# Startup order of constant and gate loads, activation-table warm-up, and the weight absolute-sum moved from the Vector to the Scalar engine in phase A

A Trainium2 kernel in raw Bass, reviewed for correctness before it was run.

## The reference

~~~python
import numpy as np
import jax
import jax.numpy as jnp
def _softmax(x, axis=-1):
    return jax.nn.softmax(x, axis=axis)
def _gelu(x):
    return jax.nn.gelu(x, approximate=True)
def _silu(x):
    return jax.nn.silu(x)
def _sigmoid(x):
    return jax.nn.sigmoid(x)
def _layernorm(x, axis=-1, eps=1e-05):
    m = jnp.mean(x, axis=axis, keepdims=True)
    v = jnp.var(x, axis=axis, keepdims=True)
    return (x - m) / jnp.sqrt(v + eps)
def _scatter_add(tgt, idx, src, axis=0):
    return tgt.at[idx].add(src)
def _segment_sum(src, seg, n):
    return jax.ops.segment_sum(src, seg, n)
kernel_name = 'mk_flamingo_gated_d1_seqx_r2_73ea10'
def setup_inputs(seed: int=0):
    np.random.seed(seed)
    _w = jnp.asarray
    def _rec_inputs():
        import jax
        import jax.numpy as jnp
        _rk = jax.random.key(seed)
        x = 2.818e-05 + 1 * jax.random.normal(jax.random.fold_in(_rk, 1), (4, 1024, 512), jnp.float32)
        _lenS = 1024 - jax.random.randint(jax.random.fold_in(_rk, 7), (4,), 0, max(1, 1024 // 4) + 1, jnp.int32)
        _lenS2 = 1024 - jax.random.randint(jax.random.fold_in(_rk, 8), (4,), 0, max(1, 1024 // 4) + 1, jnp.int32)
        _ctx_2048P = jax.random.normal(jax.random.fold_in(_rk, 11), (4, 16, 1024), jnp.float32)
        _ctx_2048c = jax.random.dirichlet(jax.random.fold_in(_rk, 511), 0.3 * jnp.ones((16,), jnp.float32), (4, 1024))
        _ctx_2048t = jnp.einsum('bsk,bkd->bsd', _ctx_2048c, _ctx_2048P)
        _ctx_2048t = _ctx_2048t * jax.lax.rsqrt(jnp.mean(jnp.square(_ctx_2048t)) + 1e-12) * 0.953939
        ctx_2048 = -0.000125008 + 0.999885 * (_ctx_2048t + 0.3 * jax.random.normal(jax.random.fold_in(_rk, 611), (4, 1024, 1024), jnp.float32))
        _validS = jnp.arange(1024)[None, :] < _lenS[:, None]
        _validS2 = jnp.arange(1024)[None, :] < _lenS2[:, None]
        _causal = jnp.tril(jnp.ones((1024, 1024), dtype=bool))
        mask_BxS2_fk1 = jnp.where(jnp.broadcast_to(_validS2[:, :], (4, 1024)), 1.0, 0.0).astype(jnp.float32)
        _g = jax.random.normal(jax.random.fold_in(_rk, 9001), (2, 1), jnp.float32)
        _g = jnp.sign(_g) * jnp.maximum(jnp.abs(_g), 1.0) + (_g == 0) * 1.0
        g_xattn = _g[0]
        g_ffn = _g[1]
        return (x, ctx_2048, mask_BxS2_fk1, g_xattn, g_ffn)
    x, ctx_2048, mask_BxS2_fk1, g_xattn, g_ffn = _rec_inputs()
    def _L0_xattn_setup():
        import jax, jax.numpy as jnp
        import numpy as np
        B, S, T = (32, 256, 256)
        SRC_SIZE, TGT_SIZE, OUT_SIZE, NUM_HEAD = (1024, 512, 512, 8)
        HEAD_DIM = OUT_SIZE // NUM_HEAD
        key = jax.random.key(seed)
        ks = jax.random.split(key, 12)
        src = jax.random.normal(ks[0], (B, S, SRC_SIZE), dtype=jnp.float32)
        tgt = jax.random.normal(ks[1], (B, T, TGT_SIZE), dtype=jnp.float32)
        src_mask = (jax.random.uniform(ks[2], (B, S)) > 0.3).astype(jnp.float32)
        src_mask = src_mask.at[:, 0].set(1.0)
        tgt_mask = (jax.random.uniform(ks[3], (B, T)) > 0.3).astype(jnp.float32)
        tgt_mask = tgt_mask.at[:, 0].set(1.0)
        def lin(k, out_f, in_f):
            return jax.random.normal(k, (out_f, in_f), dtype=jnp.float32) / np.sqrt(in_f)
        W_src = lin(ks[4], 2 * OUT_SIZE, SRC_SIZE)
        b_src = jnp.zeros((2 * OUT_SIZE,), jnp.float32)
        W_tgt = lin(ks[5], OUT_SIZE, TGT_SIZE)
        b_tgt = jnp.zeros((OUT_SIZE,), jnp.float32)
        W_out = lin(ks[6], OUT_SIZE, OUT_SIZE + TGT_SIZE)
        b_out = jnp.zeros((OUT_SIZE,), jnp.float32)
        return {'src': src, 'tgt': tgt, 'src_mask': src_mask, 'tgt_mask': tgt_mask, 'W_src': W_src, 'b_src': b_src, 'W_tgt': W_tgt, 'b_tgt': b_tgt, 'W_out': W_out, 'b_out': b_out}
    _L0_xattn_all = _L0_xattn_setup()
    _L0_xattn_in = {k: v for k, v in _L0_xattn_all.items() if k in ('W_src', 'b_src', 'W_tgt', 'b_tgt', 'W_out', 'b_out')}
    del _L0_xattn_all
    def _L0_ffn_setup():
        import jax, jax.numpy as jnp
        import numpy as np
        B, S, D_MODEL, D_HIDDEN = (4, 1024, 512, 2048)
        def act_quant(x):
            scale = 127.0 / jnp.clip(jnp.max(jnp.abs(x), axis=-1, keepdims=True), 1e-05)
            return jnp.clip(jnp.round(x * scale), -128, 127) / scale
        def weight_quant(w):
            scale = 1.0 / jnp.clip(jnp.mean(jnp.abs(w)), 1e-05)
            return jnp.clip(jnp.round(w * scale), -1, 1) / scale
        def bit_linear(x, w):
            xq = x + jax.lax.stop_gradient(act_quant(x) - x)
            wq = w + jax.lax.stop_gradient(weight_quant(w) - w)
            return jnp.einsum('bsd,hd->bsh', xq, wq)
        def depthwise_conv1d(x_bcl, w, b):
            y = jax.lax.conv_general_dilated(x_bcl, w, window_strides=(1,), padding=[(1, 1)], dimension_numbers=('NCH', 'OIH', 'NCH'), feature_group_count=x_bcl.shape[1])
            return y + b[None, :, None]
        key = jax.random.key(seed)
        ks = jax.random.split(key, 5)
        lim1 = 1.0 / np.sqrt(D_MODEL)
        lim2 = 1.0 / np.sqrt(D_HIDDEN)
        limc = 1.0 / np.sqrt(3.0)
        return {'x': jax.random.normal(ks[0], (B, S, D_MODEL), dtype=jnp.float32), 'w1': jax.random.uniform(ks[1], (D_HIDDEN, D_MODEL), jnp.float32, -lim1, lim1), 'conv_w': jax.random.uniform(ks[2], (D_HIDDEN, 1, 3), jnp.float32, -limc, limc), 'conv_b': jax.random.uniform(ks[3], (D_HIDDEN,), jnp.float32, -limc, limc), 'w2': jax.random.uniform(ks[4], (D_MODEL, D_HIDDEN), jnp.float32, -lim2, lim2)}
    _L0_ffn_all = _L0_ffn_setup()
    _L0_ffn_in = {k: v for k, v in _L0_ffn_all.items() if k in ('w1', 'conv_w', 'conv_b', 'w2')}
    del _L0_ffn_all
    return {'x': x, 'ctx_2048': ctx_2048, 'mask_BxS2_fk1': mask_BxS2_fk1, 'g_xattn': g_xattn, 'g_ffn': g_ffn, 'L0_xattn_W_src': _L0_xattn_in['W_src'], 'L0_xattn_b_src': _L0_xattn_in['b_src'], 'L0_xattn_W_tgt': _L0_xattn_in['W_tgt'], 'L0_xattn_b_tgt': _L0_xattn_in['b_tgt'], 'L0_xattn_W_out': _L0_xattn_in['W_out'], 'L0_xattn_b_out': _L0_xattn_in['b_out'], 'L0_ffn_w1': _L0_ffn_in['w1'], 'L0_ffn_conv_w': _L0_ffn_in['conv_w'], 'L0_ffn_conv_b': _L0_ffn_in['conv_b'], 'L0_ffn_w2': _L0_ffn_in['w2']}
def reference(x, ctx_2048, mask_BxS2_fk1, g_xattn, g_ffn, L0_xattn_W_src, L0_xattn_b_src, L0_xattn_W_tgt, L0_xattn_b_tgt, L0_xattn_W_out, L0_xattn_b_out, L0_ffn_w1, L0_ffn_conv_w, L0_ffn_conv_b, L0_ffn_w2):
    import jax
    import jax.numpy as jnp
    def _L0_xattn_ref(src, tgt, src_mask, tgt_mask, W_src, b_src, W_tgt, b_tgt, W_out, b_out):
        import jax, jax.numpy as jnp
        import numpy as np
        B, S, T = (32, 256, 256)
        SRC_SIZE, TGT_SIZE, OUT_SIZE, NUM_HEAD = (1024, 512, 512, 8)
        HEAD_DIM = OUT_SIZE // NUM_HEAD
        b, s, _ = src.shape
        t = tgt.shape[1]
        src_trans = jnp.einsum('bsf,of->bso', src, W_src) + b_src
        tgt_trans = jnp.einsum('btf,of->bto', tgt, W_tgt) + b_tgt
        src_trans = src_trans * src_mask[:, :, None]
        tgt_trans = tgt_trans * tgt_mask[:, :, None]
        src_key, src_val = jnp.split(src_trans, 2, axis=2)
        k = src_key.reshape(b, s, NUM_HEAD, HEAD_DIM)
        v = src_val.reshape(b, s, NUM_HEAD, HEAD_DIM)
        q = tgt_trans.reshape(b, t, NUM_HEAD, HEAD_DIM)
        scores = jnp.einsum('bthd,bshd->bhts', q, k) / np.sqrt(HEAD_DIM)
        scores = jnp.where(src_mask[:, None, None, :] == 0, -jnp.inf, scores)
        attn = jax.nn.softmax(scores, axis=-1)
        tgt_update = jnp.einsum('bhts,bshd->bthd', attn, v).reshape(b, t, OUT_SIZE)
        cat_tgt = jnp.concatenate([tgt, tgt_update], axis=2)
        return jnp.einsum('btf,of->bto', cat_tgt, W_out) + b_out
    def _L0_ffn_ref(x, w1, conv_w, conv_b, w2):
        import jax, jax.numpy as jnp
        import numpy as np
        B, S, D_MODEL, D_HIDDEN = (4, 1024, 512, 2048)
        def act_quant(x):
            scale = 127.0 / jnp.clip(jnp.max(jnp.abs(x), axis=-1, keepdims=True), 1e-05)
            return jnp.clip(jnp.round(x * scale), -128, 127) / scale
        def weight_quant(w):
            scale = 1.0 / jnp.clip(jnp.mean(jnp.abs(w)), 1e-05)
            return jnp.clip(jnp.round(w * scale), -1, 1) / scale
        def bit_linear(x, w):
            xq = x + jax.lax.stop_gradient(act_quant(x) - x)
            wq = w + jax.lax.stop_gradient(weight_quant(w) - w)
            return jnp.einsum('bsd,hd->bsh', xq, wq)
        def depthwise_conv1d(x_bcl, w, b):
            y = jax.lax.conv_general_dilated(x_bcl, w, window_strides=(1,), padding=[(1, 1)], dimension_numbers=('NCH', 'OIH', 'NCH'), feature_group_count=x_bcl.shape[1])
            return y + b[None, :, None]
        h = bit_linear(x, w1)
        h = depthwise_conv1d(h.transpose(0, 2, 1), conv_w, conv_b)
        h = h.transpose(0, 2, 1)
        h = jax.nn.silu(h)
        return bit_linear(h, w2)
    x = x + jnp.tanh(g_xattn[0]) * _L0_xattn_ref(ctx_2048, _layernorm(x, axis=-1), mask_BxS2_fk1, mask_BxS2_fk1, L0_xattn_W_src, L0_xattn_b_src, L0_xattn_W_tgt, L0_xattn_b_tgt, L0_xattn_W_out, L0_xattn_b_out)
    x = x + jnp.tanh(g_ffn[0]) * _L0_ffn_ref(_layernorm(x, axis=-1), L0_ffn_w1, L0_ffn_conv_w, L0_ffn_conv_b, L0_ffn_w2)
    return x
_drawn_inputs = setup_inputs
def setup_inputs(seed=0):
    import zlib
    import numpy as np
    out = dict(_drawn_inputs(seed))
    spreads = {'L0_xattn_b_src': (0.0, 0.1), 'L0_xattn_b_tgt': (0.0, 0.8), 'L0_xattn_b_out': (0.0, 0.1)}
    factors = {}
    for name, (base, spread) in spreads.items():
        noise = np.random.default_rng([zlib.crc32(name.encode()), seed]).standard_normal(out[name].shape)
        drawn = base * np.exp(spread * noise) if base else spread * noise
        out[name] = jnp.asarray(drawn.astype(out[name].dtype))
    for name, factor in factors.items():
        out[name] = (out[name] * factor).astype(out[name].dtype)
    return out
~~~

## The kernel before

This version passed the check below.

Parts that the change does not touch are left out, as marked.

~~~python
from contextlib import ExitStack
import concourse.bass as bass
from concourse import mybir
F32 = mybir.dt.float32
F32R = mybir.dt.float32r
BF16 = mybir.dt.bfloat16
ALU = mybir.AluOpType
ACT = mybir.ActivationFunctionType
AX = mybir.AxisListType
P = 128
B, S, D, SRC = 4, 1024, 512, 1024
H, HD = 8, 64
HID = 2048
NT = S // P
KD, KS, KH = D // P, SRC // P, HID // P
CH = 512
NCH = B * S // CH
CT = CH // P
PAIRS = H // 2
MAGIC = 12582912.0
MASKED = -(2.0 ** 120)
LN_EPS = 1e-5
ds = bass.ds
NP = 6
def flamingo_gated_block(nc, x, ctxT, mask, mask_cols, g_x, g_f, wsT, bk_cols, b_v, wtT, bq_cols, woT, b_out,
                         w1T, conv_w, conv_b, w2T, ident_d, sum_d, ones_d, out):
    kd = nc.dram_tensor("k_split", (B * PAIRS, 2, P, S), F32).ap()
    qd = nc.dram_tensor("q_split", (B * PAIRS, 2, P, S), F32).ap()
    vd = nc.dram_tensor("v_full", (B * S, D), F32).ap()
    md = nc.dram_tensor("row_max", (B * PAIRS, 16, 2, P), F32).ap()
    base_d = nc.dram_tensor("base", (B * S, D), F32).ap()
    x2_d = nc.dram_tensor("x2", (B * S, D), F32).ap()
    xi_d = nc.dram_tensor("x_int", (B * S, D), BF16).ap()
    w1q_d = nc.dram_tensor("w1_ternary", (D, HID), BF16).ap()
    w2q_d = nc.dram_tensor("w2_ternary", (HID, D), BF16).ap()
    with ExitStack() as ctx:
# ... lines 37 to 44 left out
        def sem(name):
            return ctx.enter_context(nc.semaphore(name))
        ps = ctx.enter_context(nc.psum_tensor("ps", [P, 8, 512], F32))
# ... lines 48 to 66 left out
        PERSIST = used["at"]
        wsh = sb("wsh", [P, KS, 2 * D], F32R)
        wsl = sb("wsl", [P, KS, 2 * D], F32R)
        WSTAGE = used["at"]
# ... lines 71 to 76 left out
        TOP_AB = used["at"]
# ... lines 78 to 89 left out
        TOP_A = used["at"]
        CRAW = (229344 - 4 * KS * CH) // 32 * 32
# ... lines 92 to 96 left out
        CHL = used["at"]
        chl = sb("chl", [P, 2, KS, CH], F32R)
        CHUNK_END = used["at"]
# ... lines 100 to 109 left out
        TOP_W = used["at"]
        SLOT = 4 * KS * CH
        VV = CHL + 4 * KD * CH
# ... lines 113 to 134 left out
        XN = used["at"]
# ... lines 136 to 162 left out
        D_SMALL = XN + 4 * NT * D + 8 * S
# ... lines 164 to 166 left out
        DIAG = used["at"]
# ... lines 168 to 188 left out
        hmax = sb("hmax", [P, KH, NT], F32)
        hm = sb("hm", [P, NT], F32)
        hsc = sb("hsc", [P, NT], F32)
        hdq = sb("hdq", [P, NT], F32)
        used["at"] = XN + 4 * NT * D
        row = sb("row", [P, S], F32)
        assert used["at"] <= XN + 4 * NT * D + 8 * S + 3 * 2048
        sp_gates = sem("sp_gates")
        sp_const = sem("sp_const")
        act_const = sem("act_const")
        dve_const = sem("dve_const")
        sp_wstage = [sem(f"sp_wstage{i}") for i in range(2)]
        pool_split = sem("pool_split")
        sp_xa = [[sem(f"sp_xa{i}_{j}") for j in range(CT)] for i in range(2)]
        sp_maska = sem("sp_maska")
        sp_wraw = sem("sp_wraw")
        sp_q_out = [sem(f"sp_q_out{i}") for i in range(2)]
        sp_base_out = [sem(f"sp_base_out{j}") for j in range(CT)]
        act_wh = sem("act_wh")
# ... lines 208 to 280 left out
        pe_ht = sem("pe_ht")
        pe_o = sem("pe_o")
        block = ctx.enter_context(nc.Block())
        AF_DVE = {name: i + 1 for i, name in enumerate([f"stat{j}" for j in range(CT)] + [f"aggr{j}" for j in range(CT)] + ["rstd"]
                                                       + [f"ln{j}" for j in range(CT)])}
        AF_DVE_N = len(AF_DVE)
        A_DVE = {}
        n = 0
        for name in ([f"xb{j}" for j in range(CT)] + ["q0", "q1", "ql0", "q2", "ql1", "q3", "ql2", "ql3"]
                     + ["base0", "wabs1", "base1", "wabs2", "base2", "base3"]):
            n += 1
            A_DVE[name] = n
        A_DVE_N = n
        A_ACT = {name: i + 1 for i, name in enumerate([f"qh{m}" for m in range(PAIRS)])}
        A_ACT_N = len(A_ACT)
        B_DVE = {}
        n = 0
        for name in ([f"{w}{m}" for m in range(PAIRS) for w in ("k", "kl")]
                     + [w + str(j // 2 if w[0] == "w" else j) for j in range(CT)
# ... lines 300 to 302 left out
        B_DVE_N = n
        B_ACT = {name: i + 1 for i, name in enumerate([f"kh{m}" for m in range(PAIRS)]
                                                      + [f"vh{j}" for j in range(CT)])}
        B_ACT_N = len(B_ACT)
        NG, UNITS, LEAD = B * PAIRS, 16 * B * PAIRS, 22
        LAST = 2 * NG - 1
        ZBLK = {4 * blk + 6: blk for blk in range(LAST)} | {4 * LAST + 4: LAST}
        TURNS = {8 * g - 3: g for g in range(1, NG)}
        YS = {32 * (b + 1) + i: [(b, i)] for b in range(B - 1) for i in range(NT)}
        YS[131] = [(B - 1, i) for i in range(NT)]
        MACROS = 132
        DIRECT = UNITS - NT // 2
# ... lines 315 to 338 left out
        K_PART = 10
        K_UNITS = {(m, part): 3 * m + part - 2 for m in range(PAIRS) for part in range(3) if m or part == 2}
        V_UNITS = {(0, 3): 10, (0, 6): 11, (0, 8): 12, (1, 3): 13, (1, 6): 14, (1, 8): 15,
# ... lines 342 to 353 left out
        LC_DVE, LC_DVE_N = counts([f"stat{i}" for i in range(NT)] + [f"aggr{i}" for i in range(NT)] + ["rstd", "neg", "nmr"]
                                  + [f"am{i}" for i in range(NT)] + ["amc", "rec", "asc", "adq"])
        LC_ACT, LC_ACT_N = counts(["std"] + [f"n{i}" for i in range(NT)]
                                  + [f"{w}{i - (w == 'c')}" for i in range(NT + 1) for w in ("r", "c")
                                     if not (w == "r" and i == NT) and not (w == "c" and i == 0)])
        LN_DVE, LN_DVE_N = counts([f"stat{i}" for i in range(NT)] + [f"aggr{i}" for i in range(NT)] + ["rstd"]
# ... lines 360 to 362 left out
        LN_ACT, LN_ACT_N = counts(["row"] + [f"xT{i}" for i in range(NT // 2)])
        D_DVE, D_DVE_N = counts(["g0", "g1"]
# ... lines 365 to 369 left out
        D_ACT, D_ACT_N = counts(["c1_0", "c2_0", "c1_1", "c2_1"]
# ... lines 371 to 388 left out
        N_SPLIT = len(splits)
        N_FAST = 4
        POOL_B, POOL_ALL = 2 * KS, 2 * (N_SPLIT - N_FAST)
        def turned(slot, j):
            return slice((slot + j) * P, (slot + j + 1) * P)
        def product_order(slot):
            return range(CT) if slot else range(CT - 1, -1, -1)
        def fill_order(slot):
# ... lines 397 to 401 left out
        def _(sp):
            def load_x(c, slot, j):
                sp.dma_start(xa[:, slot, j, :], x[ds(c * CH + j * P, P), :]).then_inc(sp_xa[slot][j], 16)
            def load_split(i):
                if 2 <= i < N_FAST + 2:
                    sp.wait_ge(dve_wl, i - 1)
                elif i >= 2:
                    sp.wait_ge(pool_split, 2 * (i - 1 - N_FAST))
                sp.dma_start(stage(i, splits[i][0]), splits[i][0]).then_inc(sp_wstage[i % 2], 16)
            for i, g in enumerate((g_x, g_f)):
                sp.dma_start(graw[:, i:i + 1], g.rearrange("(a n) -> a n", a=1).broadcast_to([P, 1])).then_inc(sp_gates, 16)
            for j in product_order(0):
                load_x(0, 0, j)
            sp.dma_start(ident[:], ident_d[:, 0:P]).then_inc(sp_const, 16)
            for i in range(2):
                load_split(i)
            for dst, src in ((bo[:], b_out.rearrange("(a n) -> a n", a=1).broadcast_to([P, D])),
                             (bq[:], bq_cols),
                             (bk[:], bk_cols),
                             (sumid[:], sum_d), (ones[:], ones_d),
                             (convw[:], conv_w),
                             (convb[:], conv_b)):
                sp.dma_start(dst, src).then_inc(sp_const, 16)
            for j in product_order(1):
                load_x(1, 1, j)
# ... lines 427 to 429 left out
            def a_stores(b, half):
                c = b * 2 + half
                for m in range(PAIRS):
                    sl = m % 2
                    sp.wait_ge(act_a, c * A_ACT_N + A_ACT[f"qh{m}"])
                    sp.wait_ge(dve_a, c * A_DVE_N + A_DVE[f"ql{m}"])
                    for w, t in ((0, kqh), (1, kql)):
                        sp.dma_start(qd[b * PAIRS + m, w, :, half * CH:(half + 1) * CH], t[:, sl, :].bitcast(F32)).then_inc(sp_q_out[sl], 16)
            def a_loads(b, half):
                c = b * 2 + half
                if half == 0:
                    sp.dma_start(maskb[:], mask[ds(b, 1), 0:CH].broadcast_to([P, CH])).then_inc(sp_maska, 16)
                else:
                    sp.dma_start(maskb[:], mask[ds(b, 1), CH:S].broadcast_to([P, CH])).then_inc(sp_maska, 16)
                if c:
                    sp.wait_ge(dve_a, (c - 1) * A_DVE_N + A_DVE["wabs2"])
                for i, src in enumerate((w1_flat, w2_flat)):
                    sp.dma_start(wraw[:, i, :], src[ds(c * P, P), :]).then_inc(sp_wraw, 16)
            nxt = [N_FAST]
            for b in range(B):
                for half in range(2):
                    c = 2 * b + half
                    if c:
                        sp.wait_ge(dve_a, (c - 1) * A_DVE_N + A_DVE[f"q{PAIRS - 1}"])
                    a_loads(b, half)
                    for _ in range(2):
# ... lines 456 to 459 left out
                    for p, j in enumerate(product_order(half)):
                        sp.wait_ge(dve_a, c * A_DVE_N + A_DVE[f"base{p}"])
                        if c + 2 < NCH:
                            load_x(c + 2, half, j)
                        sp.dma_start(base_d[ds(c * CH + j * P, P), :], lna[:, j, :]).then_inc(sp_base_out[j], 16)
            def load_craw(b, half):
                sp.dma_start(craw[:], ctxT[ds(b, 1), :, half * CH:(half + 1) * CH].rearrange("a (k p) s -> p (a k) s", p=P)).then_inc(sp_craw, 16)
            def load_maskb(b, half):
                sp.dma_start(maskb[:], mask[ds(b, 1), half * CH:(half + 1) * CH].broadcast_to([P, CH])).then_inc(sp_maskk, 16)
            def load_wraw(c):
                for i, src in enumerate((w1_flat, w2_flat)):
                    sp.dma_start(wraw[:, i, :], src[ds(c * P, P), :]).then_inc(sp_wraw2, 16)
            def load_qk(g):
                sp.dma_start(qh[g % 3][:].bitcast(F32), qd[g, 0]).then_inc(sp_qk[g % 3], 16)
# ... lines 474 to 482 left out
            def max_out(g):
                sp.wait_ge(dve_free4, use4["t", g] + 1)
                sp.dma_start(md[g], (mt if g else mt0)[:].bitcast(F32)).then_inc(sp_max_out, 16)
            def max_rows(g):
                sp.wait_ge(sp_max_out, 16 * (g + 1))
# ... lines 488 to 492 left out
            def b_chunk(b, half, last):
# ... lines 494 to 515 left out
                for j in range(CT):
                    sp.wait_ge(act_b, c * B_ACT_N + B_ACT[f"vh{j}"])
                    sp.sem_inc(sp_tick, 1)
                    sp.dma_start(vd[ds(c * CH + j * P, P), :], vst[:, j % 2, :]).then_inc(sp_v_out[j % 2], 16)
                    if last and half and j == 1:
                        max_out(0)
                        max_rows(0)
                    if j == (2 if last and half else CT - 1):
                        sp.wait_ge(dve_b, c * B_DVE_N + B_DVE["wb1"])
                        sp.sem_inc(sp_tick, 1)
                        for i, dst in enumerate((w1q_flat, w2q_flat)):
                            sp.dma_start(dst[ds(c * P, P), :], wtb[:, i, :]).then_inc(sp_wq_out, 16)
                if not (last and half):
                    load_wraw(c + 1)
            sp.wait_ge(pool_split, POOL_ALL)
            sp.dma_start(bv[:], b_v.rearrange("(a n) -> a n", a=1).broadcast_to([P, D])).then_inc(sp_bconst, 16)
            sp.wait_ge(dve_a, (NCH - 1) * A_DVE_N + A_DVE["wabs2"])
            load_maskb(0, 0)
            load_wraw(0)
            for j in range(CT):
                sp.wait_ge(sp_base_out[j], 16 * NCH + 16)
            sp.wait_ge(pe_ab, NCH * CT + CT)
            sp.dma_start(maskc[:], mask_cols).then_inc(sp_bconst, 16)
            for sl in range(2):
                sp.sem_inc(sp_v_out[sl], 16)
            sp.wait_ge(dve_cl, KS)
# ... lines 542 to 568 left out
            def load_xn(b):
                sp.dma_start(xn[:], x2_d[ds(b * S, S), :].rearrange("(j p) d -> p j d", p=P)).then_inc(sp_xn_in, 16)
            for g in range(NG):
                b = g // PAIRS
# ... lines 573 to 622 left out
        def _(pool):
# ... lines 624 to 638 left out
            for blk in range(2 * NG):
                for j in range(1, NT if blk < LAST else NT // 2):
# ... lines 641 to 645 left out
                    else:
                        pool.wait_ge(pool_acc, 7 * blk + j - 1)
                        first = acc[:, blk % 2, :]
                    nc.gpsimd.tensor_tensor(acc[:, blk % 2, :], first, pr[:, (8 * blk + j) % NP, :], ALU.add).then_inc(pool_acc, 1)
            with pool.Fori(0, B) as b:
                for j in range(KH):
                    pool.wait_ge(act_d, b * D_ACT_N + D_ACT[f"c2_{j}"])
                    pool.sem_inc(pool_tick, 1)
                    pool.wait_ge(dve_d, b * D_DVE_N + D_DVE[f"c0{j}"])
                    nc.gpsimd.tensor_tensor(h[j % 3][:, 0:S - 1], h[j % 3][:, 0:S - 1], last_tap[j % 2][:, 0:S - 1], ALU.add).then_inc(pool_tap, 1)
        def act_ln_std(act, b):
            act.wait_ge(dve_ln, LN_DVE[f"aggr{NT - 1}"])
            act.activation(rs2[:, 0, :], mv2[:, :, 1], ACT.Sqrt, bias=eps).then_inc(act_std2, 1)
        def act_ln_row(act, b):
            act.wait_ge(pe_row, b + 1)
# ... lines 661 to 665 left out
        def c_act(act):
            def exp(u):
# ... lines 668 to 672 left out
                act.activation(pr[:, u % NP, :], ps[:, 2 * (u % 2):2 * (u % 2) + 2, :].rearrange("p a t -> p (a t)"), ACT.Exp,
                               bias=mcol[:, (u // 64) * NT + j:(u // 64) * NT + j + 1], scale=1.0 / HD ** 0.5).then_inc(act_p, 1)
            def upper(blk):
                b, m, t = blk // 8, blk % 8 // 2, blk % 2
# ... lines 677 to 683 left out
            def layer_norm(b, k):
                an, dn = b * LC_ACT_N, b * LC_DVE_N
                if k == 10:
                    act.wait_ge(dve_lc, dn + LC_DVE[f"aggr{NT - 1}"])
                    act.activation(rs2[:, 0, :], mv2[:, :, 1], ACT.Sqrt, bias=eps).then_inc(act_lc, 1)
                if 12 <= k < 12 + NT:
                    i = k - 12
# ... lines 691 to 693 left out
                if 22 <= k < 22 + NT:
                    i = k - 22
                    act.wait_ge(dve_lc, dn + LC_DVE["asc"])
                    act.activation(lnx[:, i, :], lnx[:, i, :], ACT.Identity, bias=magic, scale=asc[:, i:i + 1]).then_inc(act_lc, 1)
                if 23 <= k < 23 + NT:
                    i = k - 23
                    act.wait_ge(act_lc, an + LC_ACT[f"r{i}"])
                    if i == 0 and b:
                        act.wait_ge(sp_xi_out, 16 * b)
                    act.activation(xic[:, i, :], lnx[:, i, :], ACT.Copy, bias=-MAGIC).then_inc(act_lc, 1)
            for s in range(MACROS):
                for a in range(2):
# ... lines 706 to 720 left out
        def _(act):
            def std(c):
                act.wait_ge(dve_af, c * AF_DVE_N + AF_DVE[f"aggr{CT - 1}"])
                act.activation(rstd[:, 0, :], mv[:, :, 1], ACT.Sqrt, bias=eps).then_inc(act_std, 1)
            def a_chunk(c, slot, first, last):
                if first:
                    for k in range(KD):
                        act.wait_ge(pe_at, k + 1)
                        act.activation(lth[:, k, 0:CH], ps[:, k, :], ACT.Copy).then_inc(act_th, 1)
                    for i in range(N_FAST // 2, N_FAST):
                        weight_hi(i)
                    act.wait_ge(sp_const, 128)
                    act.activation(identb[:], ident[:], ACT.Copy).then_inc(act_const, 1)
                if not last:
                    std(c + 1)
                for m in range(PAIRS):
                    act.wait_ge(dve_a, c * A_DVE_N + A_DVE[f"q{m}"])
                    act.wait_ge(sp_q_out[m % 2], c * 64 + 32 * (m // 2) + 32)
                    act.activation(kqh[:, m % 2, :], kq[:, m % 2, :], ACT.Copy).then_inc(act_a, 1)
                if not last:
                    act.wait_ge(pe_at, c * KD + 2 * KD)
                    for p, j in enumerate(fill_order(1 - slot)):
                        if p:
                            act.wait_ge(pe_ab, c * CT + CT + p)
                            act.wait_ge(dve_tl, c * CT + CT + p)
                        act.activation(lth[:, :, turned(1 - slot, j)], ps[:, 0:KD, j * P:(j + 1) * P], ACT.Copy).then_inc(act_th, 1)
            def weight_hi(i):
                act.wait_ge(sp_wstage[i % 2], 16 * (i // 2 + 1))
                act.activation(splits[i][1], stage(i, splits[i][1]), ACT.Copy).then_inc(act_wh, 1)
            act.wait_ge(sp_gates, 32)
            act.activation(cst[:, 0:2], graw, ACT.Tanh).then_inc(act_const, 1)
            act.wait_ge(dve_const, 1)
            std(0)
            for i in range(N_FAST // 2):
                weight_hi(i)
            for sl in range(2):
                act.sem_inc(sp_q_out[sl], 32)
            for slot in range(2):
                a_chunk(slot, slot, slot == 0, False)
            with act.Fori(1, B - 1) as b:
                for slot in range(2):
                    a_chunk(b * 2 + slot, slot, False, False)
# ... lines 763 to 769 left out
            def b_chunk(b, half, last):
# ... lines 771 to 777 left out
                for j in range(CT):
                    act.wait_ge(dve_b, c * B_DVE_N + B_DVE[f"v{j}"])
                    act.wait_ge(sp_v_out[j % 2], c * 32 + 16 * (j // 2) + 16)
                    act.activation(vst[:, j % 2, :], vf[:], ACT.Copy, scale=maskc[:, ds(c * CT + j, 1)]).then_inc(act_b, 1)
            act.wait_ge(pe_aq, NCH * PAIRS)
            split_hi(0, 0)
# ... lines 784 to 796 left out
            def ffn(b, nxt):
# ... lines 798 to 807 left out
                def integers(i):
                    if i == 0:
                        for part, cols in (("a", slice(0, HID // 2)), ("", slice(HID // 2, HID))):
                            act.wait_ge(dve_d, dn + D_DVE["sc0" + part])
                            act.activation(hi8[:, 0, cols], hT[:, 0, cols], ACT.Copy, bias=-MAGIC).then_inc(act_d, 1)
                        return
                    act.wait_ge(dve_d, dn + D_DVE[f"sc{i}"])
                    if i >= 2:
                        act.wait_ge(pe_ht, b * (NT + 1) + i)
                    act.activation(hi8[:, i % 2, :], hT[:, i, :], ACT.Copy, bias=-MAGIC).then_inc(act_d, 1)
                taps(0)
                taps(1)
# ... lines 820 to 858 left out
        def ln_steps(dve, b):
# ... lines 860 to 875 left out
            def maxes(i0):
                for i in range(i0, i0 + 4):
                    done(f"ln{i}")
                    dve.tensor_reduce(amax[:, i:i + 1], xn[:, i, :], AX.X, ALU.max, apply_absolute_value=True).then_inc(dve_ln, 1)
            def scales():
                done(f"am{NT - 1}")
# ... lines 882 to 889 left out
            def integers(i0):
                for i in range(i0, i0 + 4):
                    dve.tensor_scalar(xn[:, i, :], xn[:, i, :], asc[:, i:i + 1], MAGIC, ALU.mult, ALU.add).then_inc(dve_ln, 1)
                    done(f"xr{i}")
                    dve.tensor_scalar(xi[:, i, :], xn[:, i, :], MAGIC, None, ALU.subtract).then_inc(dve_ln, 1)
            return [lambda: stats(0), lambda: stats(4), aggregate, normal, lambda: maxes(0),
                    lambda: (maxes(4), scales()), lambda: integers(0), lambda: integers(4)]
        def dve_tops(dve, n):
# ... lines 898 to 908 left out
            if n % 16 == 15:
                dve.wait_ge(dve_free4, use4["a", n] + 1)
                dve.wait_ge(dve_free5, use5["b", n] + 1)
                if g:
                    dve.wait_ge(pe_mt, g)
                dve.tensor_reduce(nmt[:, 0:16], nmv[:].rearrange("p (c k) -> p c k", k=2), AX.X, ALU.min).then_inc(dve_nm, 1)
        def dve_bias(dve, b):
            dve.wait_ge(sp_mrow[b % 2], 16 * (b // 2 + 1))
# ... lines 917 to 926 left out
        def c_dve(dve):
# ... lines 928 to 946 left out
            def finish(b, i):
# ... lines 948 to 950 left out
                dve.scalar_tensor_tensor(out=bx[:, i, :], in0=ps[:, y_bank(b, i), :], scalar=gate_x, in1=bx[:, i, :],
                                         op0=ALU.mult, op1=ALU.add).then_inc(dve_free5, 1)
            def layer_norm(b, k):
                dn = b * LC_DVE_N
# ... lines 955 to 969 left out
                if 13 <= k < 13 + NT:
                    i = k - 13
                    dve.wait_ge(act_lc, b * LC_ACT_N + LC_ACT[f"n{i}"])
                    dve.tensor_reduce(amax[:, i:i + 1], lnx[:, i, :], AX.X, ALU.max, apply_absolute_value=True).then_inc(dve_lc, 1)
                if k == 21:
                    done(f"am{NT - 1}")
# ... lines 976 to 1015 left out
        def _(dve):
            dve.memset(magic, MAGIC)
            dve.memset(eps, LN_EPS).then_inc(dve_const, 1)
            def norm(b, slot):
                c = b * 2 + slot
                fn = c * AF_DVE_N
# ... lines 1022 to 1029 left out
                dve.wait_ge(act_std, c + 1)
                dve.reciprocal(rstd[:, 1, :], rstd[:, 0, :]).then_inc(dve_af, 1)
                dve.wait_ge(dve_af, fn + AF_DVE["rstd"])
                for j in order:
                    if not (isinstance(c, int) and c == 0):
# ... lines 1035 to 1040 left out
            def a_chunk(b, slot, first, last):
                c = b * 2 + slot
                dn, an = c * A_DVE_N, c * A_ACT_N
                order = product_order(slot)
                if first:
                    for k in range(KD):
                        dve.wait_ge(act_th, k + 1)
                        dve.tensor_tensor(ltl[:, k, 0:CH], ps[:, k, :], lth[:, k, 0:CH].bitcast(F32), ALU.subtract).then_inc(dve_tl, 1)
                    for i in range(N_FAST // 2, N_FAST):
                        weight_lo(i)
                    dve.wait_ge(act_const, 1)
                    dve.wait_ge(sp_const, 128)
                    dve.tensor_scalar(bo[:], bo[:], gate_x, None, ALU.mult).then_inc(dve_const, 1)
                    dve.wait_ge(dve_const, 2)
                for j in order:
                    dve.tensor_tensor(xa[:, slot, j, :], xa[:, slot, j, :], bo[:], ALU.add).then_inc(dve_a, 1)
                if not last:
                    norm(b + slot, 1 - slot)
                def q(m):
                    dve.wait_ge(pe_aq, c * PAIRS + m + 1)
                    if m >= 2:
                        dve.wait_ge(dve_a, dn + A_DVE[f"ql{m - 2}"])
                    dve.scalar_tensor_tensor(out=kq[:, m % 2, :], in0=ps[:, 4 + m, :], scalar=bq[:, m:m + 1], in1=maskb[:],
                                             op0=ALU.add, op1=ALU.mult).then_inc(dve_a, 1)
                def q_low(m):
                    dve.wait_ge(act_a, an + A_ACT[f"qh{m}"])
                    dve.wait_ge(dve_a, dn + A_DVE[f"q{m}"])
                    dve.tensor_tensor(kql[:, m % 2, :], kq[:, m % 2, :], kqh[:, m % 2, :].bitcast(F32), ALU.subtract).then_inc(dve_a, 1)
                def turned_low(p):
                    j = fill_order(1 - slot)[p]
                    cols = turned(1 - slot, j)
                    dve.wait_ge(act_th, c * CT + CT + p + 1)
                    dve.tensor_tensor(ltl[:, :, cols], ps[:, 0:KD, j * P:(j + 1) * P], lth[:, :, cols].bitcast(F32),
                                      ALU.subtract).then_inc(dve_tl, 1)
                def base(p):
                    dve.wait_ge(pe_ab, c * CT + CT + p + 1)
                    dve.wait_ge(dve_a, dn + A_DVE[f"xb{p}"])
                    dve.scalar_tensor_tensor(out=lna[:, order[p], :], in0=ps[:, 4 + p, :], scalar=gate_x, in1=xa[:, slot, order[p], :],
                                             op0=ALU.mult, op1=ALU.add).then_inc(dve_a, 1)
                def weight_sum(i):
                    dve.tensor_reduce(wabs[:, i, ds(c, 1)], wraw[:, i, :], AX.X, ALU.add,
                                      apply_absolute_value=True).then_inc(dve_a, 1)
                dve.wait_ge(sp_maska, c * 16 + 16)
                q(0)
                q(1)
                q_low(0)
                q(2)
                q_low(1)
                q(3)
                q_low(2)
                q_low(3)
                if not last:
                    dve.wait_ge(pe_at, c * KD + 2 * KD)
                dve.wait_ge(sp_wraw, c * 32 + 32)
                for p in range(CT):
                    if not last:
                        turned_low(p)
                    base(p)
                    if p < 2:
                        weight_sum(p)
            for j in range(CT):
                dve.sem_inc(sp_base_out[j], 16)
            norm(0, 0)
            for i in range(N_FAST // 2):
                weight_lo(i)
            for slot in range(2):
                a_chunk(0, slot, slot == 0, False)
            with dve.Fori(1, B - 1) as b:
                for slot in range(2):
# ... lines 1110 to 1117 left out
            def b_chunk(b, half, last):
# ... lines 1119 to 1123 left out
                for m in range(PAIRS):
# ... lines 1125 to 1127 left out
                    dve.scalar_tensor_tensor(out=kq[:, m % 2, :], in0=ps[:, m, :], scalar=bk[:, m:m + 1], in1=maskb[:],
                                             op0=ALU.add, op1=ALU.mult).then_inc(dve_b, 1)
                    dve.wait_ge(act_b, an + B_ACT[f"kh{m}"])
                    dve.wait_ge(dve_b, dn + B_DVE[f"k{m}"])
                    dve.tensor_tensor(kql[:, m % 2, :], kq[:, m % 2, :], kqh[:, m % 2, :].bitcast(F32), ALU.subtract).then_inc(dve_b, 1)
                for j in range(CT):
                    dve.wait_ge(pe_bv, c * CT + 8 + j + 1)
                    if j:
                        dve.wait_ge(act_b, an + B_ACT[f"vh{j - 1}"])
                    dve.tensor_tensor(vf[:], ps[:, 4 + j, :], bv[:], ALU.add).then_inc(dve_b, 1)
                    if j % 2 == 0:
                        ternary(c, j // 2)
            def ternary(c, i):
                if i == 0:
                    dve.wait_ge(sp_wraw2, c * 32 + 32)
                    dve.wait_ge(sp_wq_out, c * 32 + 16)
                dve.tensor_scalar(wraw[:, i, :], wraw[:, i, :], wscale[:, i:i + 1], MAGIC, ALU.mult, ALU.add).then_inc(dve_b, 1)
                dve.wait_ge(dve_b, c * B_DVE_N + B_DVE[f"wr{i}"])
                dve.tensor_scalar(wraw[:, i, :], wraw[:, i, :], MAGIC + 1.0, MAGIC - 1.0, ALU.min, ALU.max).then_inc(dve_b, 1)
                dve.wait_ge(dve_b, c * B_DVE_N + B_DVE[f"wc{i}"])
                dve.tensor_scalar(wtb[:, i, :], wraw[:, i, :], MAGIC, None, ALU.subtract).then_inc(dve_b, 1)
            dve.wait_ge(dve_a, NCH * A_DVE_N)
            split_lo(0, 0)
            N = 1.0 / (D * HID)
            dve.tensor_reduce(wmean, wabs[:], AX.X, ALU.add).then_inc(dve_const, 1)
            dve.wait_ge(pe_wsum, 1)
            dve.tensor_scalar(wmean, ps[:, 7, 0:2], N, 1e-5, ALU.mult, ALU.max).then_inc(dve_const, 1)
            dve.wait_ge(dve_const, 4)
            dve.reciprocal(wscale, wmean).then_inc(dve_const, 1)
            dve.tensor_scalar(deq1, wmean[:, 0:1], 1.0 / 127.0, None, ALU.mult).then_inc(dve_const, 1)
            dve.tensor_scalar(deq2, wmean[:, 1:2], gate_f, 1.0 / 127.0, ALU.mult, ALU.mult).then_inc(dve_const, 1)
            dve.wait_ge(dve_const, 7)
            dve.wait_ge(sp_bconst, 32)
            with dve.Fori(0, B - 1) as b:
# ... lines 1162 to 1164 left out
            def last_chunk():
# ... lines 1166 to 1171 left out
                for m in range(PAIRS):
# ... lines 1173 to 1178 left out
                    dve.scalar_tensor_tensor(out=kq[:, m % 2, :], in0=ps[:, m, :], scalar=bk[:, m:m + 1], in1=maskb[:],
                                             op0=ALU.add, op1=ALU.mult).then_inc(dve_b, 1)
                    dve_tops(dve, K_UNITS[m, 2])
                    dve.wait_ge(act_b, an + B_ACT[f"kh{m}"])
                    dve.wait_ge(dve_b, dn + B_DVE[f"k{m}"])
                    dve.tensor_tensor(kql[:, m % 2, :], kq[:, m % 2, :], kqh[:, m % 2, :].bitcast(F32), ALU.subtract).then_inc(dve_b, 1)
                for j in range(CT):
# ... lines 1186 to 1191 left out
                    if j:
                        dve.wait_ge(act_b, an + B_ACT[f"vh{j - 1}"])
                    dve.tensor_tensor(vf[:], ps[:, 4 + j, :], bv[:], ALU.add).then_inc(dve_b, 1)
                    dve_tops(dve, V_UNITS[j, KS])
                    if j % 2 == 0:
# ... lines 1197 to 1199 left out
            def ffn(b, nxt):
# ... lines 1201 to 1203 left out
                def biggest(j):
                    dve.wait_ge(act_d, an + D_ACT[f"silu{j}"])
                    dve.tensor_reduce(hmax[:, j, :], hT[:, :, j * P:(j + 1) * P], AX.X, ALU.max, apply_absolute_value=True).then_inc(dve_d, 1)
                def round_up(i):
                    if i == 0:
                        for cols in (slice(0, HID // 2), slice(HID // 2, HID)):
                            dve.tensor_scalar(hT[:, 0, cols], hT[:, 0, cols], hsc[:, 0:1], MAGIC, ALU.mult, ALU.add).then_inc(dve_d, 1)
                        return
                    dve.tensor_scalar(hT[:, i, :], hT[:, i, :], hsc[:, i:i + 1], MAGIC, ALU.mult, ALU.add).then_inc(dve_d, 1)
                if b:
                    dve.wait_ge(act_ln, b * LN_ACT_N + LN_ACT["row"])
                    for j in range(2):
                        dve_scaled(dve, b, j)
                for j in range(KH):
                    done(f"g{j}")
                    dve.wait_ge(act_d, an + D_ACT[f"c2_{j}"])
                    dve.scalar_tensor_tensor(out=h[j % 3][:, 1:S], in0=pair(j)[:, 0:S - 1], scalar=convw[:, j, 0:1], in1=h[j % 3][:, 1:S],
                                             op0=ALU.mult, op1=ALU.add).then_inc(dve_d, 1)
                    if j >= 2:
                        biggest(j - 2)
# ... lines 1224 to 1227 left out
                done(f"hmax{KH - 1}")
                dve.tensor_reduce(hm[:], hmax[:].rearrange("p j i -> p i j"), AX.X, ALU.max).then_inc(dve_d, 1)
                done("hm")
                dve.tensor_scalar(hm[:], hm[:], 1e-5, None, ALU.max).then_inc(dve_d, 1)
# ... lines 1232 to 1245 left out
                for i in range(NT):
# ... lines 1247 to 1251 left out
                    dve.scalar_tensor_tensor(out=x2[:, i, :], in0=ps[:, i % 2, :], scalar=hdq[:, i:i + 1], in1=x2[:, i, :],
                                             op0=ALU.mult, op1=ALU.add).then_inc(dve_d, 1)
            for b in range(B):
                ffn(b, b + 1 < B)
# ... lines 1256 to 1300 left out
        def pe_rows(pe, g):
            pe.wait_ge(dve_nm, g + 1)
            pe.wait_ge(dve_free4, use4["t", g])
            pe.transpose(ps[:, turn_bank(g), 0:P], nmt[:], ident[:]).then_inc(pe_mt, 1)
        def c_pe(pe):
            def score(u):
# ... lines 1307 to 1338 left out
            def sums(blk):
                pe.wait_ge(pool_acc, 7 * blk + (7 if blk < LAST else 3))
                pe.wait_ge(dve_free4, use4["z", blk])
                for e in range(2):
# ... lines 1343 to 1401 left out
        def _(pe):
            def turn(c):
                pe.wait_ge(dve_af, c * AF_DVE_N + AF_DVE_N)
                for k in range(KD):
                    for j in range(CT):
                        last = pe.transpose(ps[:, k, j * P:(j + 1) * P], lna[:, j, k * P:(k + 1) * P], ident[:])
                    last.then_inc(pe_at, 1)
            def a_chunk(c, slot, first, last):
                for k in range(KD):
                    if first:
# ... lines 1412 to 1415 left out
                    for m in range(PAIRS):
                        if k == 0 and not first:
                            pe.wait_ge(dve_a, (c - 1) * A_DVE_N + A_DVE[f"base{m}"])
                        wh, wl, acc = wqh[:, k, m * P:(m + 1) * P], wql[:, k, m * P:(m + 1) * P], ps[:, 4 + m, :]
                        pe.matmul(acc, wh, hi, start=k == 0, stop=False)
# ... lines 1421 to 1425 left out
                    turn(c + 1)
                if first:
                    pe.wait_ge(dve_wl, N_FAST)
                for p, j in enumerate(product_order(slot)):
                    pe.wait_ge(dve_a, c * A_DVE_N + A_DVE[f"q{p}"])
                    split_mm(pe, ps[:, 4 + p, :], lambda k: (lth[:, k, turned(slot, j)], ltl[:, k, turned(slot, j)]),
                             lambda k: (wo1h[:, k, :], wo1l[:, k, :]), KD).then_inc(pe_ab, 1)
            pe.sem_inc(pe_ab, CT)
            pe.sem_inc(pe_bv, 8)
            pe.wait_ge(sp_const, 128)
            turn(0)
            pe.wait_ge(dve_wl, 2)
            for slot in range(2):
                a_chunk(slot, slot, slot == 0, False)
            with pe.Fori(1, B - 1) as b:
                for slot in range(2):
                    a_chunk(b * 2 + slot, slot, False, False)
            for slot in range(2):
                a_chunk(NCH - 2 + slot, slot, False, slot == 1)
            pe.wait_ge(pool_split, POOL_B)
            def b_chunk(b, half, first):
                c = b * 2 + half
                if not first:
# ... lines 1449 to 1458 left out
                if first:
                    pe.wait_ge(dve_const, 3)
                    pe.matmul(ps[:, 7, 0:2], ones[:], wmean, start=True, stop=True).then_inc(pe_wsum, 1)
                    pe.wait_ge(dve_const, 4)
                for j in range(CT):
# ... lines 1464 to 1497 left out
            def ffn(b, nxt):
# ... lines 1499 to 1531 left out
                for i in range(NT):
                    if i + 1 < NT and i:
                        turn_h(i + 1)
                    pe.wait_ge(act_d, an + D_ACT[f"hT{i}" if i else "hTa0"])
                    if i >= 2:
                        pe.wait_ge(dve_d, dn + D_DVE[f"o{i - 2}"])
# ... lines 1538 to 1551 left out
_INS = ["x", "ctxT", "mask", "mask_cols", "g_x", "g_f", "wsT", "bk_cols", "b_v", "wtT", "bq_cols", "woT", "b_out",
        "w1T", "conv_w", "conv_b", "w2T", "ident", "sumid", "ones"]
def kernel(**inputs):
# ... lines 1555 to 1585 left out
    for name in _INS:
        v = np.ascontiguousarray(arrays[name])
        feed[f"in_{name}"] = v
        args.append(nc.dram_tensor(f"in_{name}", v.shape, mybir.dt.from_np(v.dtype), kind="ExternalInput").ap())
    out = nc.dram_tensor("out_0", (B * S, D), F32, kind="ExternalOutput").ap()
# ... lines 1591 to 1594 left out
~~~

## The change

The change shortens the start of the kernel and takes load off the Vector engine in phase A. The identity matrix gets its own semaphore and is loaded ahead of the gates and small constants, so the first transposes can begin sooner. The Tanh for the gates moves behind the first evictions, with tiny Sqrt activations placed so that the Sqrt table is loaded off the critical path. The absolute sums of the two weight matrices become `ACT.Abs` activations with `accum_out` on the Scalar engine, and the second layer norm is issued before the bias is scaled.

~~~diff
--- before.py
+++ after.py
@@ -194,8 +194,10 @@
         row = sb("row", [P, S], F32)
         assert used["at"] <= XN + 4 * NT * D + 8 * S + 3 * 2048
         sp_gates = sem("sp_gates")
         sp_const = sem("sp_const")
+        sp_ident = sem("sp_ident")
+        act_wabs = sem("act_wabs")
         act_const = sem("act_const")
         dve_const = sem("dve_const")
         sp_wstage = [sem(f"sp_wstage{i}") for i in range(2)]
         pool_split = sem("pool_split")
@@ -286,9 +288,9 @@
         AF_DVE_N = len(AF_DVE)
         A_DVE = {}
         n = 0
         for name in ([f"xb{j}" for j in range(CT)] + ["q0", "q1", "ql0", "q2", "ql1", "q3", "ql2", "ql3"]
-                     + ["base0", "wabs1", "base1", "wabs2", "base2", "base3"]):
+                     + ["base0", "base1", "base2", "base3"]):
             n += 1
             A_DVE[name] = n
         A_DVE_N = n
         A_ACT = {name: i + 1 for i, name in enumerate([f"qh{m}" for m in range(PAIRS)])}
@@ -407,15 +409,15 @@
                     sp.wait_ge(dve_wl, i - 1)
                 elif i >= 2:
                     sp.wait_ge(pool_split, 2 * (i - 1 - N_FAST))
                 sp.dma_start(stage(i, splits[i][0]), splits[i][0]).then_inc(sp_wstage[i % 2], 16)
+            for j in product_order(0):
+                load_x(0, 0, j)
+            sp.dma_start(ident[:], ident_d[:, 0:P]).then_inc(sp_ident, 16)
+            for i in range(2):
+                load_split(i)
             for i, g in enumerate((g_x, g_f)):
                 sp.dma_start(graw[:, i:i + 1], g.rearrange("(a n) -> a n", a=1).broadcast_to([P, 1])).then_inc(sp_gates, 16)
-            for j in product_order(0):
-                load_x(0, 0, j)
-            sp.dma_start(ident[:], ident_d[:, 0:P]).then_inc(sp_const, 16)
-            for i in range(2):
-                load_split(i)
             for dst, src in ((bo[:], b_out.rearrange("(a n) -> a n", a=1).broadcast_to([P, D])),
                              (bq[:], bq_cols),
                              (bk[:], bk_cols),
                              (sumid[:], sum_d), (ones[:], ones_d),
@@ -441,9 +443,9 @@
                     sp.dma_start(maskb[:], mask[ds(b, 1), 0:CH].broadcast_to([P, CH])).then_inc(sp_maska, 16)
                 else:
                     sp.dma_start(maskb[:], mask[ds(b, 1), CH:S].broadcast_to([P, CH])).then_inc(sp_maska, 16)
                 if c:
-                    sp.wait_ge(dve_a, (c - 1) * A_DVE_N + A_DVE["wabs2"])
+                    sp.wait_ge(act_wabs, 2 * c)
                 for i, src in enumerate((w1_flat, w2_flat)):
                     sp.dma_start(wraw[:, i, :], src[ds(c * P, P), :]).then_inc(sp_wraw, 16)
             nxt = [N_FAST]
             for b in range(B):
@@ -528,9 +530,10 @@
                 if not (last and half):
                     load_wraw(c + 1)
             sp.wait_ge(pool_split, POOL_ALL)
             sp.dma_start(bv[:], b_v.rearrange("(a n) -> a n", a=1).broadcast_to([P, D])).then_inc(sp_bconst, 16)
-            sp.wait_ge(dve_a, (NCH - 1) * A_DVE_N + A_DVE["wabs2"])
+            sp.wait_ge(dve_a, (NCH - 1) * A_DVE_N + A_DVE[f"q{PAIRS - 1}"])
+            sp.wait_ge(act_wabs, 2 * NCH)
             load_maskb(0, 0)
             load_wraw(0)
             for j in range(CT):
                 sp.wait_ge(sp_base_out[j], 16 * NCH + 16)
@@ -728,9 +731,12 @@
                         act.wait_ge(pe_at, k + 1)
                         act.activation(lth[:, k, 0:CH], ps[:, k, :], ACT.Copy).then_inc(act_th, 1)
                     for i in range(N_FAST // 2, N_FAST):
                         weight_hi(i)
-                    act.wait_ge(sp_const, 128)
+                    act.wait_ge(sp_gates, 32)
+                    act.activation(cst[:, 0:2], graw, ACT.Tanh).then_inc(act_const, 1)
+                    sqrt_table()
+                    act.wait_ge(sp_ident, 16)
                     act.activation(identb[:], ident[:], ACT.Copy).then_inc(act_const, 1)
                 if not last:
                     std(c + 1)
                 for m in range(PAIRS):
@@ -743,14 +749,24 @@
                         if p:
                             act.wait_ge(pe_ab, c * CT + CT + p)
                             act.wait_ge(dve_tl, c * CT + CT + p)
                         act.activation(lth[:, :, turned(1 - slot, j)], ps[:, 0:KD, j * P:(j + 1) * P], ACT.Copy).then_inc(act_th, 1)
+                        if p in (1, 2):
+                            weight_sum(c, p - 1)
+                else:
+                    for i in range(2):
+                        weight_sum(c, i)
+            def weight_sum(c, i):
+                if i == 0:
+                    act.wait_ge(sp_wraw, c * 32 + 32)
+                act.activation(wraw[:, i, :], wraw[:, i, :], ACT.Abs, accum_out=wabs[:, i, ds(c, 1)]).then_inc(act_wabs, 1)
+            def sqrt_table():
+                act.activation(rstd[:, 0, 0:1], eps, ACT.Sqrt, bias=eps)
             def weight_hi(i):
                 act.wait_ge(sp_wstage[i % 2], 16 * (i // 2 + 1))
                 act.activation(splits[i][1], stage(i, splits[i][1]), ACT.Copy).then_inc(act_wh, 1)
-            act.wait_ge(sp_gates, 32)
-            act.activation(cst[:, 0:2], graw, ACT.Tanh).then_inc(act_const, 1)
             act.wait_ge(dve_const, 1)
+            sqrt_table()
             std(0)
             for i in range(N_FAST // 2):
                 weight_hi(i)
             for sl in range(2):
@@ -1047,15 +1063,16 @@
                         dve.wait_ge(act_th, k + 1)
                         dve.tensor_tensor(ltl[:, k, 0:CH], ps[:, k, :], lth[:, k, 0:CH].bitcast(F32), ALU.subtract).then_inc(dve_tl, 1)
                     for i in range(N_FAST // 2, N_FAST):
                         weight_lo(i)
+                    norm(b + slot, 1 - slot)
                     dve.wait_ge(act_const, 1)
-                    dve.wait_ge(sp_const, 128)
+                    dve.wait_ge(sp_const, 112)
                     dve.tensor_scalar(bo[:], bo[:], gate_x, None, ALU.mult).then_inc(dve_const, 1)
                     dve.wait_ge(dve_const, 2)
                 for j in order:
                     dve.tensor_tensor(xa[:, slot, j, :], xa[:, slot, j, :], bo[:], ALU.add).then_inc(dve_a, 1)
-                if not last:
+                if not (first or last):
                     norm(b + slot, 1 - slot)
                 def q(m):
                     dve.wait_ge(pe_aq, c * PAIRS + m + 1)
                     if m >= 2:
@@ -1076,11 +1093,8 @@
                     dve.wait_ge(pe_ab, c * CT + CT + p + 1)
                     dve.wait_ge(dve_a, dn + A_DVE[f"xb{p}"])
                     dve.scalar_tensor_tensor(out=lna[:, order[p], :], in0=ps[:, 4 + p, :], scalar=gate_x, in1=xa[:, slot, order[p], :],
                                              op0=ALU.mult, op1=ALU.add).then_inc(dve_a, 1)
-                def weight_sum(i):
-                    dve.tensor_reduce(wabs[:, i, ds(c, 1)], wraw[:, i, :], AX.X, ALU.add,
-                                      apply_absolute_value=True).then_inc(dve_a, 1)
                 dve.wait_ge(sp_maska, c * 16 + 16)
                 q(0)
                 q(1)
                 q_low(0)
@@ -1090,15 +1104,12 @@
                 q_low(2)
                 q_low(3)
                 if not last:
                     dve.wait_ge(pe_at, c * KD + 2 * KD)
-                dve.wait_ge(sp_wraw, c * 32 + 32)
                 for p in range(CT):
                     if not last:
                         turned_low(p)
                     base(p)
-                    if p < 2:
-                        weight_sum(p)
             for j in range(CT):
                 dve.sem_inc(sp_base_out[j], 16)
             norm(0, 0)
             for i in range(N_FAST // 2):
@@ -1148,8 +1159,9 @@
                 dve.tensor_scalar(wtb[:, i, :], wraw[:, i, :], MAGIC, None, ALU.subtract).then_inc(dve_b, 1)
             dve.wait_ge(dve_a, NCH * A_DVE_N)
             split_lo(0, 0)
             N = 1.0 / (D * HID)
+            dve.wait_ge(act_wabs, 2 * NCH)
             dve.tensor_reduce(wmean, wabs[:], AX.X, ALU.add).then_inc(dve_const, 1)
             dve.wait_ge(pe_wsum, 1)
             dve.tensor_scalar(wmean, ps[:, 7, 0:2], N, 1e-5, ALU.mult, ALU.max).then_inc(dve_const, 1)
             dve.wait_ge(dve_const, 4)
@@ -1431,9 +1443,9 @@
                     split_mm(pe, ps[:, 4 + p, :], lambda k: (lth[:, k, turned(slot, j)], ltl[:, k, turned(slot, j)]),
                              lambda k: (wo1h[:, k, :], wo1l[:, k, :]), KD).then_inc(pe_ab, 1)
             pe.sem_inc(pe_ab, CT)
             pe.sem_inc(pe_bv, 8)
-            pe.wait_ge(sp_const, 128)
+            pe.wait_ge(sp_ident, 16)
             turn(0)
             pe.wait_ge(dve_wl, 2)
             for slot in range(2):
                 a_chunk(slot, slot, slot == 0, False)
~~~

## The check

The check is the build for the chip, then a run in the instruction-level simulator with its race detector on. The run must end, and the outputs must be finite and agree with the reference within bounds. The ways it can end:

A. it passes
B. a data race: two accesses to the same memory (SBUF, PSUM or DRAM) that nothing orders, a PSUM bank conflict among them
C. a semaphore race: a wait that different increments can meet, or an increment or clear that is not ordered with a wait and can change what the wait sees
D. deadlock or hang: instructions wait on each other for ever, whether the build finds the cycle, the simulator stops, or the run times out
E. NaN or inf turns up in an output or on the way
F. wrong values: finite, but they differ from the reference by more than the check allows
G. a read of memory that was never written or still holds another tile's data, or an access out of bounds
H. the build refuses the kernel: no space, an operand or instruction that the hardware rules do not allow, or a check of the builder such as low-precision accumulation
I. the chip stops the program with an error

## The review, before the run

**Constants.** `sp_const` now counts `bo, bq, bk, sumid, ones, convw, convb`, which is 7 × 16 = 112. DVE waits for exactly 112 before using `bo` and `bq`. `ident` alone raises `sp_ident` to 16, and both PE and ACT wait for that.
- PE no longer waits for the small constants directly. Its first shown use of `ones` follows `pe.wait_ge(dve_const, 3)`, and DVE reaches count 2 only after its 112 wait. The order is therefore transitive.
- The later users of `convw` and `convb` also sit behind DVE.

**Gates.** ACT waits for `sp_gates` 32 before Tanh. `act_const` still counts Tanh as 1 and `identb` as 2. The first shown reader of the gates is the `bo` scaling, after `dve.wait_ge(act_const, 1)`.

**Moved norm(1).** It now precedes the `act_const` wait.
- DVE issues stats and aggregates, then waits for `act_std` 2. ACT reaches `std(1)` after two weight splits, Tanh and `identb`, and none of these needs a later DVE instruction. There is no cycle.
- norm(1) reads `xa` slot 1, while `xb` writes slot 0. `lna` was already read by `turn(0)`, because DVE has waited for `act_th`, hence `pe_at`. The norm is issued once, since the later call is guarded by `not (first or last)`.

**dve_a counts.** The list is now 4 `xb`, 8 `q`/`ql` and 4 `base`, so `A_DVE_N` is 16. The body issues 16 increments in that order. Shown waits use the names, and no shown wait still names `wabs`.

**wraw and wabs.** SP writes `wraw`, and ACT reads and overwrites it in place after `act.wait_ge(sp_wraw, c * 32 + 32)`.
- SP reloads only after `sp.wait_ge(act_wabs, 2 * c)`. Each chunk gives two increments, at p = 1 and 2, or both in the `else` branch of the last chunk. Eight chunks give 16 = `2 * NCH`.
- When SP reaches chunk c it has already waited for `base3` of c−1. That needs `turned_low(3)`, hence ACT's p = 3 eviction, which follows both sums. The wait therefore cannot block in a cycle.
- Phase B reloads `maskb` after `q3` of the last chunk and `wraw` after `act_wabs` 16. Overwriting `wraw` with absolute values does no harm, because phase B fetches the raw weights again.
- DVE reduces `wabs` only after `dve.wait_ge(act_wabs, 2 * NCH)`. All 16 columns are written once each.

**PSUM.** The sums touch no PSUM. The ACT and DVE evictions still alternate through `dve_tl` and `act_th`.

**Numerics.** Abs is an exact function and the accumulation is fp32. A different summation order moves the weight mean by rounding only.

**Builder.** `accum_out=wabs[:, i, ds(c, 1)]` has a register offset inside `Fori`. A register offset on a ScalarE scale operand (`maskc[:, ds(...)]`) was already accepted, and DVE already wrote `wabs` this way. The combination with `accum_out` is new.

**Least trusted place.** `sqrt_table()` writes `rstd[:, 0, 0:1]` with no `then_inc`, and `std` later writes all of `rstd[:, 0, :]`.
- The second dummy write is ordered after DVE's `reciprocal` of chunk 0, through `dve_af` → PE `turn(0)` → `pe_at`.
- DVE reads after `act_std`, which a later ACT instruction raises. The code already relies on in-order completion of this kind: `memset(magic)` has no increment and `memset(eps)` carries it.
- What remains is a write after a write on ScalarE with only program order between them. The Trainium skill page "PSUM — Partial Sum Buffer" calls the ScalarE queue strict FIFO. The same-engine hazard measured in "VectorE: DVE Perf Modes" is read-after-write, and nothing reads the dummy value before `std` replaces it. A detector that demands a semaphore for same-engine write-after-write would report it.

Chances: A 57%, B 25%, C 2%, D 4%, E 2%, F 2%, G 1%, H 6%, I 1%.

Forecast: A

## The result

The version failed with a data race.

~~~text
RaceCondition: Single-core race (core 0)
WRITE(rstd_80) without proper synchronization with prior op WRITE(rstd_80) which is Activation instruction #1, but this WRITE is only synchronized with Activation instructions through #0.
Prior Instruction I-2005 : ACT Activation wait:S[dve_const]>=1 out=[dt.float32@rstd_80_set:[[8, 128], [1, 1]]] in=[dt.float32@cst_53_set+2:[[16, 128], [1, 1]], dt.float32@cst_53_set+2:[[16, 128], [1, 1]], 1, 0] func=ActivationFunctionType.Sqrt 
Current Instruction I-2007 : ACT Activation wait:S[dve_af]>=8 out=[dt.float32@rstd_80_set:[[8, 128], [1, 4]]] in=[dt.float32@mv_79_set+1:[[8, 128], [2, 4]], dt.float32@cst_53_set+2:[[16, 128], [1, 1]], 1, 0] func=ActivationFunctionType.Sqrt  update:S[act_std]++1
~~~

## The repair

A later version passed the same check. Against the failing version:

~~~diff
--- before.py
+++ after.py
@@ -728,19 +728,19 @@
             def a_chunk(c, slot, first, last):
                 if first:
                     for k in range(KD):
                         act.wait_ge(pe_at, k + 1)
                         act.activation(lth[:, k, 0:CH], ps[:, k, :], ACT.Copy).then_inc(act_th, 1)
                     for i in range(N_FAST // 2, N_FAST):
                         weight_hi(i)
                     act.wait_ge(sp_gates, 32)
                     act.activation(cst[:, 0:2], graw, ACT.Tanh).then_inc(act_const, 1)
-                    sqrt_table()
+                    sqrt_table(1)
                     act.wait_ge(sp_ident, 16)
                     act.activation(identb[:], ident[:], ACT.Copy).then_inc(act_const, 1)
                 if not last:
                     std(c + 1)
                 for m in range(PAIRS):
                     act.wait_ge(dve_a, c * A_DVE_N + A_DVE[f"q{m}"])
                     act.wait_ge(sp_q_out[m % 2], c * 64 + 32 * (m // 2) + 32)
                     act.activation(kqh[:, m % 2, :], kq[:, m % 2, :], ACT.Copy).then_inc(act_a, 1)
                 if not last:
@@ -753,25 +753,25 @@
                         if p in (1, 2):
                             weight_sum(c, p - 1)
                 else:
                     for i in range(2):
                         weight_sum(c, i)
             def weight_sum(c, i):
                 if i == 0:
                     act.wait_ge(sp_wraw, c * 32 + 32)
                 act.activation(wraw[:, i, :], wraw[:, i, :], ACT.Abs, accum_out=wabs[:, i, ds(c, 1)]).then_inc(act_wabs, 1)
-            def sqrt_table():
-                act.activation(rstd[:, 0, 0:1], eps, ACT.Sqrt, bias=eps)
+            def sqrt_table(i):
+                act.activation(cst[:, 13 + i:14 + i], eps, ACT.Sqrt, bias=eps)
             def weight_hi(i):
                 act.wait_ge(sp_wstage[i % 2], 16 * (i // 2 + 1))
                 act.activation(splits[i][1], stage(i, splits[i][1]), ACT.Copy).then_inc(act_wh, 1)
             act.wait_ge(dve_const, 1)
-            sqrt_table()
+            sqrt_table(0)
             std(0)
             for i in range(N_FAST // 2):
                 weight_hi(i)
             for sl in range(2):
                 act.sem_inc(sp_q_out[sl], 32)
             for slot in range(2):
                 a_chunk(slot, slot, slot == 0, False)
             with act.Fori(1, B - 1) as b:
                 for slot in range(2):
~~~

## Why

**The fault.** The change adds a throwaway activation whose only purpose is to load the Sqrt table early:

`act.activation(rstd[:, 0, 0:1], eps, ACT.Sqrt, bias=eps)`

It writes column 0 of `rstd[:, 0, :]` and carries no `then_inc`. The next activation in code order is `std(0)`, which writes all four columns:

`act.activation(rstd[:, 0, :], mv[:, :, 1], ACT.Sqrt, bias=eps).then_inc(act_std, 1)`

**Matching the message.** The prior instruction waits on `dve_const` 1 and writes one column, which is the first `sqrt_table()` call. The current one waits on `dve_af` 8. `AF_DVE` numbers `stat0` to `stat3` as 1 to 4 and `aggr0` to `aggr3` as 5 to 8, so the wait of 8 is `std(c)` with c = 0.

That wait proves that DVE has finished its aggregates. DVE has waited for nothing from ACT by then, and the dummy raises nothing that could be waited for.

The dummy is the first activation ACT issues in the code shown. "only synchronized with Activation instructions through #0", against a prior instruction #1, fits ACT knowing none of its own activations to be finished. Both write column 0, so the tool reports a write after a write.

**Why the old version was clean.** Its writes to `rstd[:, 0, :]` in this phase were `std` calls, ordered by a round trip. `std(c)` raises `act_std`, DVE waits `dve.wait_ge(act_std, c + 1)`, and only then goes on to the `dve_af` counts that `std(c + 1)` waits for. The dummy stands outside that loop.

**The second call.** The `sqrt_table()` inside `a_chunk` has the same fault by reading. `std(1)` waits for `dve_af` 13 + 8 = 21. In the code shown, DVE gets there without observing any ACT increment raised after that dummy; even `act_const` 1 is raised by the Tanh before it. The tool stopped at the first pair, so this second report was not run.

**The repair.** The decisive line is

`act.activation(cst[:, 13 + i:14 + i], eps, ACT.Sqrt, bias=eps)`

The dummy output no longer shares bytes with `rstd`. The parameter `i`, passed by `sqrt_table(0)` and `sqrt_table(1)`, gives each call its own column, so the two dummies do not overwrite each other either. Every changed line of the repair belongs to this; the `weight_sum` and `weight_hi` lines around it are context only.

This is a cure. The conflicting pair of accesses is gone, and no wait or flag was adjusted to quiet the report. No other code shown reads or writes the dummies' columns, so they need no ordering.

**Other parts of the change.** The new semaphores, the moved gate load, the moved `norm` and the `ACT.Abs` sums are untouched by the repair, and the version containing them passed.

**Not settled.** The definition of `cst` is among the lines left out. That columns 13 and 14 are otherwise unused rests on the repaired version passing. An alternative is to keep `rstd` as the target, give the dummy an increment, and have ACT wait for it before `std`; this was not run.

## On a chip

Nothing shown settles whether it does harm: ScalarE's queue is first in, first out, but the Trainium skill page "ScalarE: Activation LUTs" states that back-to-back ACTIVATEs overlap by about 93 ns, and no measurement of two overlapping ScalarE writes to one address is given. If the dummy's write did land last, column 0 would hold sqrt(2e-5), about 0.0045, in place of one tile's standard deviation, and that tile's layer norm would be wrong.

## The review in hindsight

The review named the cause exactly, down to the missing `then_inc` and a detector that "demands a semaphore for same-engine write-after-write", and gave B 25%. It then forecast A.

What went wrong is the weighing: the review cited ScalarE's strict FIFO queue and the lack of a reader of the dummy value, and still put A first. Its `memset` precedent was right where it stood, for DVE's read after `act_std`, but it does not reach the two ScalarE writes. There, other engines wait on an increment raised by a later instruction of the same engine, and the two memsets write separate constants. Here the second writer itself must have observed the first, and no increment exists to observe.

The code shows its own rule for this case. Before DVE rewrites `kq`, it waits for its own earlier work: `dve.wait_ge(dve_a, dn + A_DVE[f"ql{m - 2}"])`. `ternary` likewise waits on `dve_b` between its first and second in-place rewrites of `wraw` on the same engine. An engine that trusted program order would need neither wait.

The review also traced the chain protecting the second dummy against DVE's `reciprocal`. Of the dummy and `std` it said that there is "only program order between them", and that was right: for the first dummy and `std(0)` the only wait, `dve_af` 8, carries nothing from ACT.

## What to carry to other kernels

A warm-up or dummy activation is still a write, so give it scratch bytes that nothing else touches, and a separate place for each call. In a kernel with hand-placed semaphores, check two writes by one engine other than TensorE to the same bytes as if two engines made them: find the increment, of the first or of a later compute instruction of its engine, that the second, directly or through another engine, has waited for, or an explicit drain between them. This check accepted an instruction with no `then_inc` for readers elsewhere that wait on a later increment of its engine (`memset(magic)` here), but such an increment does not by itself order it against the next write on its own engine.
